# A change to a kernel

A Trainium2 kernel in Tile for eight cores. Each change is traced through the code before it is run; then its result is given, and at the end why.

## The inputs

From the reference program:

~~~python
kernel_name = 'mk_conv_seq_d1_conv_nhwc192_7ff0d2'
~~~

The reference program's inputs, by name, type and shape, before any split over the cores:

~~~text
x: bfloat16 [16, 64, 64, 192]
L0_conv_g1: bfloat16 [192]
L0_conv_b1: bfloat16 [192]
L0_conv_w_qkv: bfloat16 [192, 576]
L0_conv_b_qkv: bfloat16 [576]
L0_conv_rel_pos: bfloat16 [6, 15, 15]
L0_conv_w_proj: bfloat16 [192, 192]
L0_conv_b_proj: bfloat16 [192]
L0_conv_g2: bfloat16 [192]
L0_conv_b2: bfloat16 [192]
L0_conv_w_mlp1: bfloat16 [192, 768]
L0_conv_b_mlp1: bfloat16 [768]
L0_conv_w_mlp2: bfloat16 [768, 192]
L0_conv_b_mlp2: bfloat16 [192]
~~~

## The kernel

This version passes the check below.

~~~python
from contextlib import ExitStack
import ml_dtypes
import numpy as np
from concourse import mybir, bass
from concourse.libnrt import PhysicalAddress, get_dma_mask_from_physical, logical_to_physical_core_id
import concourse.tile as tile
BF = mybir.dt.bfloat16
F32 = mybir.dt.float32
ACTF = mybir.ActivationFunctionType
ALU = mybir.AluOpType
AX = mybir.AxisListType
ENG = mybir.EngineType
NST = 16
NSB = 6
def input_shard_spec():
    return {"x": (("core_a", "core_b", "hbm"), None, None, None)}
def host_tables():
    ident = np.eye(128, dtype=np.float32)
    permf = np.zeros((128, 128), np.float32)
    for c in range(8):
        for gg in range(2):
            for pr in range(8):
                permf[pr * 16 + (2 * c + gg + 1) % 16, c * 16 + gg * 8 + pr] = 1
    permb = np.zeros((128, 128), np.float32)
    for w in range(2):
        for s in range(4):
            for gg in range(2):
                for pr in range(8):
                    permb[w * 64 + s * 16 + gg * 8 + pr, s * 32 + pr * 4 + 2 * w + gg] = 1
    p = np.arange(128)
    lo_r = ((p & 7) < 4).astype(np.float32)
    lo_c = (((p >> 3) & 1) == 0).astype(np.float32)
    w1 = (p >= 64)
    msk = np.stack([lo_r, 1 - lo_r, np.where(w1, lo_c, 1), np.where(w1, 1 - lo_c, 1)], 1).astype(np.float32)
    permr = np.zeros((128, 128), np.float32)
    for w in range(2):
        for s in range(4):
            for gg in range(2):
                for pr in range(8):
                    permr[(7 - 4 * gg - s) * 8 + 7 - pr, w * 64 + s * 16 + gg * 8 + pr] = 1
    return np.concatenate([ident, permf, permb, permr], 1).astype(ml_dtypes.bfloat16), msk
def kernel(tc, ins, outs):
    nc = tc.nc
    x = ins["x"][:, :, :, :]
    out = outs[0][:, :, :, :]
    g1, b1 = ins["L0_conv_g1"], ins["L0_conv_b1"]
    w_qkv, b_qkv = ins["L0_conv_w_qkv"], ins["L0_conv_b_qkv"]
    rel_pos = ins["L0_conv_rel_pos"]
    w_proj, b_proj = ins["L0_conv_w_proj"], ins["L0_conv_b_proj"]
    g2, b2 = ins["L0_conv_g2"], ins["L0_conv_b2"]
    w_m1, b_m1 = ins["L0_conv_w_mlp1"], ins["L0_conv_b_mlp1"]
    w_m2, b_m2 = ins["L0_conv_w_mlp2"], ins["L0_conv_b_mlp2"]
    with ExitStack() as es:
        es.enter_context(nc.allow_non_contiguous_dma(reason="small parameter vectors"))
        es.enter_context(nc.allow_low_precision("bf16 activations"))
        es.enter_context(tc.manual_schedule())
        pers = es.enter_context(tc.tile_pool(name="pers", bufs=1))
        dpool = es.enter_context(tc.tile_pool(name="dram", bufs=1, space=bass.MemoryType.DRAM))
        wk = es.enter_context(tc.tile_pool(name="wk", bufs=2))
        land = [dpool.tile([7, 128, 768], BF, name=f"land{i}") if i < NST - NSB else pers.tile([128, 7, 768], BF, name=f"land{i}") for i in range(NST)]
        xt = [pers.tile([128, 768], BF, name=f"x{i}") for i in range(NST)]
        def rows(i):
            b, r = divmod(i, 8)
            if r < 7:
                return [(0, 128, b, 8 * r + 4, 8)]
            return [(0, 64, b, 60, 4), (64, 64, b, 0, 4)]
        def load(i):
            for p0, n, b, r0, nr in rows(i):
                nc.sync.dma_start(out=xt[i][p0:p0 + n, :], in_=x[b, r0:r0 + nr, :, :].rearrange("r (g s) c -> (r g) (s c)", s=4))
        perm_h, msk_h = host_tables()
        perm_d = nc.inline_tensor(perm_h, name="host_tables_0")
        msk_d = nc.inline_tensor(msk_h, name="host_tables_1")
        one_d = nc.inline_tensor(np.ones((1, NST * 1024), ml_dtypes.bfloat16), name="host_tables_2")
        perms = pers.tile([128, 512], BF, name="perms")
        wq = pers.tile([96, 2, 576], BF, name="wq")
        vecs = pers.tile([96, 4, 2], BF, name="vecs")
        bq = pers.tile([1, 576], BF, name="bq")
        wp = pers.tile([97, 2, 192], BF, name="wp")
        msk = pers.tile([128, 4], F32, name="msk")
        relr = wk.tile([64, 6, 120], BF, name="relr", tag="qk", bufs=2)
        w1 = pers.tile([96, 2, 768], BF, name="w1")
        bm1 = pers.tile([128, 6], BF, name="bm1")
        w2 = pers.tile([128, 6, 192], BF, name="w2")
        b2bc = pers.tile([128, 192], BF, name="b2bc")
        aTa = pers.tile([97, NST, 2, 512], BF, name="aTa")
        aT = [aTa[:, i] for i in range(NST)]
        def half(v):
            return v[:].rearrange("(a p) -> p a", p=96)
        load(0)
        nc.scalar.dma_start(out=wq[:], in_=w_qkv[:, :].rearrange("(a p) n -> p a n", p=96))
        nc.scalar.dma_start(out=vecs[:, 0, :], in_=half(g1))
        nc.scalar.dma_start(out=vecs[:, 1, :], in_=half(b1))
        nc.scalar.dma_start(out=bq[:], in_=b_qkv[:].unsqueeze(0))
        nc.sync.dma_start(out=perms[:], in_=perm_d[:, :])
        load(1)
        rp = rel_pos[:, :, :]
        for cj in range(8):
            src = bass.AP(rp.tensor, rp.offset + cj, [[15, 8], [225, 6], [1, 113]])
            nc.sync.dma_start(out=relr[8 * cj:8 * cj + 8, :, 0:113], in_=src)
        load(2)
        nc.sync.dma_start(out=msk[:], in_=msk_d[:, :])
        load(3)
        nc.sync.dma_start(out=wp[0:96, :, :], in_=w_proj[:, :].rearrange("(a p) n -> p a n", p=96))
        nc.sync.dma_start(out=wp[96:97, 0, :], in_=b_proj[:].unsqueeze(0))
        nc.sync.dma_start(out=aTa[96:97, :, :, :], in_=one_d[:, :].rearrange("p (i a n) -> p i a n", i=NST, a=2))
        for i in range(4, NST):
            load(i)
        nc.sync.dma_start(out=vecs[:, 2, :], in_=half(g2))
        nc.sync.dma_start(out=vecs[:, 3, :], in_=half(b2))
        nc.sync.dma_start(out=w1[:], in_=w_m1[:, :].rearrange("(a p) n -> p a n", p=96))
        nc.sync.dma_start(out=bm1[:], in_=b_m1[:].rearrange("(a p) -> p a", p=128))
        nc.sync.dma_start(out=w2[:], in_=w_m2[:, :].rearrange("(a p) n -> p a n", p=128))
        nc.sync.dma_start(out=b2bc[:], in_=b_m2[:].partition_broadcast(128))
        ident, permf, permb, permr = (perms[:, 128 * k:128 * k + 128] for k in range(4))
        vecf = pers.tile([96, 4, 2], F32, name="vecf")
        wqs = pers.tile([97, 2, 576], BF, name="wqs")
        w1s = w1
        bm1f = pers.tile([128, 6], F32, name="bm1f")
        hTp = [pers.tile([97, 2, 512], BF, name=f"hT{k}") for k in range(2)]
        for h in hTp:
            nc.gpsimd.memset(h[96:97, :, :], 1.0)
        nc.gpsimd.memset(wp[96:97, 1, :], 0.0)
        b1z = pers.tile([96, 2, 97], BF, name="b1z")
        onz = pers.tile([1, 97], BF, name="onz")
        nc.gpsimd.memset(b1z[:], 0.0)
        nc.gpsimd.memset(onz[:], 0.0)
        nc.gpsimd.memset(onz[:, 96:97], 1.0)
        mhalf = pers.tile([128, 4], F32, name="mhalf")
        nc.gpsimd.memset(mhalf[:], -0.5)
        EB = [pers.tile([128, 3, 4, 2, 64], BF, name=f"eb{k}") for k in range(2)]
        NV = 3
        V = [pers.tile([128, 4, 6, 33], BF, name=f"v{i}") for i in range(NV)]
        for v in V:
            nc.gpsimd.memset(v[:, :, :, 32:33], 1.0)
        rb = pers.tile([128, 6, 64], BF, name="rb")
        zr = pers.tile([128, NST, 24], F32, name="zr")
        ones = pers.tile([128, 1], BF, name="ones")
        nc.gpsimd.memset(ones[:], 1.0)
        ot = [pers.tile([128, 768], BF, name="o0")] + xt[1:]
        S = {}
        def setup_qkv(ps):
            nc.vector.tensor_copy(vecf[:, 0:2, :], vecs[:, 0:2, :])
            for a in range(2):
                nc.vector.tensor_scalar(wqs[0:96, a, :], wq[:, a, :], vecf[:, 0, a:a + 1], None, ALU.mult)
            nc.vector.tensor_copy(b1z[:, :, 96], vecs[:, 1, :])
            pq, _ = bank3("pq")
            cols = ((0, 384), (384, 576))
            for j, (c0, c1) in enumerate(cols):
                n = c1 - c0
                for a in range(2):
                    nc.tensor.matmul(pq[j][0:97, 0:n], b1z[:, a, :], wq[:, a, c0:c1], start=(a == 0), stop=False)
                nc.tensor.matmul(pq[j][0:97, 0:n], onz[:], bq[:, c0:c1], start=False, stop=True)
            for j, (c0, c1) in enumerate(cols):
                n = c1 - c0
                nc.scalar.activation(wqs[96:97, 0, c0:c1], pq[j][96:97, 0:n], ACTF.Copy)
                nc.vector.tensor_tensor(wqs[96:97, 1, c0:c1], pq[j][96:97, 0:n], wqs[96:97, 0, c0:c1], ALU.subtract)
        def setup_bias(ps):
            _, rj = bank3("relj")
            relj = rj[:].rearrange("p a n -> p (a n)")[:, 0:768].rearrange("p (h n) -> p h n", h=6)
            for k in range(3):
                nc.tensor.matmul(relj[:, 2 * k:2 * k + 2, 0:113], permr[0:64, :], relr[:, 2 * k:2 * k + 2, 0:113], start=True, stop=True)
            ee = wk.tile([128, 6, 512], BF, name="ee", tag="gl", bufs=2)
            e0, e1, f0, f1 = (ee[:, :, 64 * k:64 * k + 64] for k in range(4))
            for h in range(6):
                for s in range(4):
                    nc.scalar.activation(rb[:, h, s * 16:s * 16 + 16].rearrange("p (g r) -> p g r", g=2),
                                         relj[:, h, 0:120].rearrange("p (r k) -> p r k", k=15)[:, :, s:8:4].rearrange("p r g -> p g r"), ACTF.Copy)
            nc.scalar.activation(e0, rb[:], ACTF.Exp)
            S["e"] = (e0, e1, f0, f1)
        def setup_masks():
            e0, e1, f0, f1 = S["e"]
            for dst, src, r, col in ((e1, e0, 8, 2), (f0, e0, 4, 0), (f1, e1, 4, 0)):
                d = dst.rearrange("p h (q a r) -> p h q a r", a=2, r=r)
                s_ = src.rearrange("p h (q a r) -> p h q a r", a=2, r=r)
                for v in range(2):
                    nc.vector.tensor_scalar(d[:, :, :, v, :], s_[:, :, :, v, :], msk[:, col + v:col + v + 1], None, ALU.mult)
        def setup_table(k, t, eng):
            lo, hi = S["e"][2 * k:2 * k + 2]
            srcT = hi if t == 3 else lo
            eng.tensor_copy(EB[k][:, :, t, :, :], srcT.rearrange("p (b a) i -> p a b i", b=2))
        def setup_mlp(ps):
            nc.vector.tensor_copy(vecf[:, 2:4, :], vecs[:, 2:4, :])
            pm = bank3("pm")[0][0][:, 0:6]
            for m in range(6):
                for a in range(2):
                    nc.tensor.matmul(pm[:, m:m + 1], w1[:, a, 128 * m:128 * m + 128], vecs[:, 3, a:a + 1], start=(a == 0), stop=(a == 1))
            nc.vector.tensor_tensor(bm1f[:], pm, bm1[:], ALU.add)
            for a in range(2):
                nc.vector.tensor_scalar(w1s[:, a, :], w1[:, a, :], vecf[:, 2, a:a + 1], None, ALU.mult)
        ps = es.enter_context(tc.tile_pool(name="ps", bufs=1, space=bass.MemoryType.PSUM))
        half_es = ExitStack()
        half_pool = [half_es.enter_context(tc.tile_pool(name="psa", bufs=1, space=bass.MemoryType.PSUM))]
        slow_pool = []
        def buf(shape, name, fast=True, bufs=2, dt=BF):
            if fast:
                return wk.tile(shape, dt, name=name, tag=name, bufs=bufs)
            return slow_pool[-1].tile(shape, dt, name=name + "_f", tag=name + "_f", bufs=1)
        def ln_stats(key, src, fast=True):
            st = buf([128, 4, 6], "st", fast, dt=F32)
            mv = buf([128, 4, 2], "mv", fast, dt=F32)
            ve = buf([128, 4], "ve", fast, dt=F32)
            rs = buf([128, 4], "rs", fast, dt=F32)
            for s in range(4):
                nc.vector.bn_stats(st[:, s, :], src[:, s, :])
            for s in range(4):
                nc.vector.bn_aggr(mv[:, s, :], st[:, s, :])
            nc.gpsimd.tensor_scalar(ve[:], mv[:, :, 1], 1e-5, None, ALU.add)
            nc.gpsimd.tensor_tensor(rs[:], ve[:], mhalf[:], ALU.pow)
            S[key] = (src, mv, rs)
        def ln_apply(key, on_pool, fast=True):
            src, mv, rs = S.pop(key)
            xn = buf([128, 4, 192], "xn", fast)
            for s in range(4):
                eng = nc.gpsimd if s < on_pool else nc.vector
                eng.tensor_scalar(xn[:, s, :], src[:, s, :], mv[:, s, 0:1], rs[:, s:s + 1], ALU.subtract, ALU.mult)
            S[key] = xn
        def xs_of(i):
            return xt[i][:].rearrange("p (s c) -> p s c", s=4)
        def mm_tile(shape, name):
            return half_pool[-1].tile(shape, F32, name=name, tag="mm", bufs=3)
        def bank3(name):
            if len(half_pool) == 1:
                t = half_pool[0].tile([128, 3, 512], F32, name=name, tag="sc", bufs=2)
                return [t[:, j] for j in range(3)], t
            return [mm_tile([128, 512], name)[:] for _ in range(3)], None
        def a_fwd(i, fast=True):
            xn = S.pop(("a", i))
            pt = ps.tile([96, 2, 512], BF, name="pt", tag="pt", bufs=2)
            for a in range(2):
                pv = pt[:, a, :].rearrange("p (c s q) -> p c s q", c=8, s=4)
                for s in range(4):
                    nc.tensor.transpose(pv[:, :, s, :], xn[:, s, 96 * a:96 * a + 96], permf)
            hT = hTp[i % 2]
            nc.vector.tensor_copy(hT[0:96, :, :], pt[:])
            S["h", i] = hT
        def qk_chunk(dst, hT, m):
            for a in range(2):
                nc.tensor.matmul(dst[0:96, :], wqs[:, a, 96 * m:96 * m + 96], hT[:, a, :], start=(a == 0), stop=(a == 1))
        def a_qkv(i):
            hT = S.pop(("h", i))
            qk = buf([96, 4, 512], "qk")
            banks, whole = bank3("pqk")
            for m in range(3):
                qk_chunk(banks[m], hT, m)
            if whole is not None:
                nc.scalar.activation(qk[:, 0:3, :], whole[0:96, :, :], ACTF.Copy)
            else:
                for m in range(3):
                    nc.scalar.activation(qk[:, m, :], banks[m][0:96, :], ACTF.Copy)
            S["r", i] = (hT, qk)
        def a_kv(i):
            hT, qk = S.pop(("r", i))
            v = V[i % NV]
            banks, whole = bank3("pkv")
            qk_chunk(banks[0], hT, 3)
            for t in range(4):
                for a in range(2):
                    nc.tensor.matmul(banks[1 + t // 2][:, 192 * (t % 2):192 * (t % 2) + 192], hT[:, a, 128 * t:128 * t + 128], wqs[:, a, 384:576], start=(a == 0), stop=(a == 1))
            nc.scalar.activation(qk[:, 3, :], banks[0][0:96, :], ACTF.Copy)
            if whole is not None:
                nc.scalar.activation(v[:, :, :, 0:32].rearrange("p (b t) h d -> p b (t h) d", b=2),
                                     whole[:, 1:3, 0:384].rearrange("p b (n d) -> p b n d", d=32), ACTF.Copy)
            else:
                for th in range(2):
                    nc.scalar.activation(v[:, 2 * th:2 * th + 2, :, 0:32],
                                         banks[1 + th][:, 0:384].rearrange("p (t h d) -> p t h d", t=2, h=6), ACTF.Copy)
            S["q", i] = (qk, v)
        def scores(sc, qk, stat, mov):
            for t in range(4):
                for hb in range(2):
                    for hh in range(3):
                        for w in range(2):
                            c0 = (2 * t + w) * 64
                            o0 = 128 * t + 64 * hb
                            nc.tensor.matmul(sc[hh][64 * w:64 * w + 64, o0:o0 + 64],
                                             qk[32 * hh:32 * hh + 32, stat + hb, c0:c0 + 64],
                                             qk[32 * hh:32 * hh + 32, mov + hb, c0:c0 + 64], start=True, stop=True,
                                             tile_position=(32 * hh, 64 * w))
        def a_scores(i):
            qk, v = S.pop(("q", i))
            banks, sc = bank3("sc")
            scores(banks, qk, 2, 0)
            pe = buf([128, 3, 4, 2, 64], "pe")
            nc.scalar.activation(pe[:].rearrange("p a t b i -> p a (t b i)"), sc[:], ACTF.Exp, scale=float(32 ** -0.5))
            S["s", i] = (v, pe)
        def a_table(i):
            v, pe = S.pop(("s", i))
            pp = buf([128, 3, 4, 2, 64], "pp")
            nc.vector.tensor_tensor(pp[:], pe[:], EB[1 if i % 8 == 7 else 0][:], ALU.mult)
            S["t", i] = (v, pp)
        def a_pv(i, fast=True):
            v, pp = S.pop(("t", i))
            po = [ps.tile([128, 2, 6, 33], F32, name=f"po{k}", tag="pt", bufs=2) for k in range(2)]
            for ph in range(2):
                for tt in range(2):
                    for h in range(6):
                        hb, hh = divmod(h, 3)
                        for w in range(2):
                            k = w ^ ph
                            t = 2 * k + tt
                            nc.tensor.matmul(po[k][64 * w:64 * w + 64, tt, h, :],
                                             pp[64 * w:64 * w + 64, hh, t, hb, :],
                                             v[64 * w:64 * w + 64, t, h, :], start=True, stop=True,
                                             tile_position=(64 * w, 64 * w))
            at = buf([128, 4, 192], "atk")
            for k in range(2):
                z = zr[:, i, 12 * k:12 * k + 12]
                nc.vector.reciprocal(z, po[k][:, :, :, 32])
                zz = z.rearrange("p (t h) -> p t h", t=2)
                nc.vector.tensor_tensor(at[:, 2 * k:2 * k + 2, :].rearrange("p t (h d) -> p t h d", h=6),
                                        po[k][:, :, :, 0:32], zz.unsqueeze(3).to_broadcast([128, 2, 6, 32]), ALU.mult)
            S["p", i] = at
        def a_back(i):
            at = S.pop(("p", i))
            pt = ps.tile([96, 2, 512], BF, name="pt", tag="pt", bufs=2)
            for a in range(2):
                pv = pt[:, a, :].rearrange("p (q g) -> p q g", g=16)
                for t in range(4):
                    nc.tensor.transpose(pv[:, :, 4 * t:4 * t + 4], at[:, t, 96 * a:96 * a + 96], permb)
            d = aT[i][0:96, :, :].rearrange("p a (q g) -> p (a q) g", g=16)
            s_ = pt[:].rearrange("p a (q g) -> p (a q) g", g=16)
            nc.scalar.activation(d[:, :, 1:16], s_[:, :, 0:15], ACTF.Copy)
            nc.scalar.activation(d[:, :, 0:1], s_[:, :, 15:16], ACTF.Copy)
        chk = pers.tile([128, NST * 24 + 1], BF, name="chk")
        def guard_rows(i0, i1):
            zf = zr[:, i0:i1, :].rearrange("p i z -> p (i z)")
            lo = wk.tile([128, (i1 - i0) * 24], BF, name="zlo", tag="zlo", bufs=1)
            nc.vector.tensor_scalar(lo[:], zf, float(2.0 ** -100), None, ALU.is_ge)
            nc.vector.scalar_tensor_tensor(chk[:, 24 * i0:24 * i1], zf, float(2.0 ** 40), lo[:], ALU.is_le, ALU.mult)
        def guard_bias():
            rm = wk.tile([128, 1], F32, name="rm", tag="rm", bufs=1)
            nc.vector.tensor_reduce(rm[:], rb[:].rearrange("p h i -> p (h i)"), AX.X, ALU.max, apply_absolute_value=True)
            nc.vector.tensor_scalar(chk[:, NST * 24:NST * 24 + 1], rm[:], 40.0, None, ALU.is_le)
        def guard_count():
            pc = mm_tile([1, NST * 24 + 1], "pc")
            nc.tensor.matmul(pc[:], ones[:], chk[:], start=True, stop=True)
            S["pc"] = pc
        def guard():
            cnt = wk.tile([1, 1], F32, name="cnt", tag="cnt", bufs=1)
            nc.vector.tensor_reduce(cnt[:], S.pop("pc")[:], AX.X, ALU.min)
            t = wk.tile([1, 1], mybir.dt.int32, name="bad", tag="bad", bufs=1)
            nc.vector.tensor_scalar(t[:], cnt[:], 127.5, None, ALU.is_lt)
            return t
        def guard_flag():
            guard_count()
            bad[0] = guard()
        def diag_transpose(dst, src):
            for f in range(dst.shape[1]):
                for w in range(2):
                    sl = slice(64 * w, 64 * w + 64)
                    nc.tensor.matmul(dst[sl, f, :], src[sl, f, :], ident[sl, sl], start=True, stop=True, tile_position=(64 * w, 64 * w))
        def redo(g):
            with tc.tile_pool(name=f"slow{g}", bufs=1) as sp:
                slow_pool.append(sp)
                rt = mm_tile([128, 6, 64], "rt")
                diag_transpose(rt, rb)
                lb = [sp.tile([128, 3, 2, 64], BF, name=f"lb{k}") for k in range(4)]
                neg = sp.tile([128, 4], F32, name="neg")
                nc.vector.tensor_scalar(neg[:], msk[:], 1.0, 1e30, ALU.subtract, ALU.mult)
                nc.vector.tensor_copy(lb[0][:], rt[:].rearrange("p (b a) i -> p a b i", b=2))
                for dst, src_, r, col in ((1, 0, 8, 2), (2, 0, 4, 0), (3, 1, 4, 0)):
                    d = lb[dst][:].rearrange("p a b (q v r) -> p (a b q) v r", v=2, r=r)
                    s_ = lb[src_][:].rearrange("p a b (q v r) -> p (a b q) v r", v=2, r=r)
                    for v in range(2):
                        nc.vector.tensor_scalar(d[:, :, v, :], s_[:, :, v, :], neg[:, col + v:col + v + 1], None, ALU.add)
                for i in range(8 * g, 8 * g + 8):
                    ln_stats(("a", i), xs_of(i), False)
                    ln_apply(("a", i), 0, False)
                    a_fwd(i, False)
                    a_qkv(i)
                    a_kv(i)
                    qk, v = S.pop(("q", i))
                    sc, _ = bank3("sc")
                    scores(sc, qk, 0, 2)
                    f = wk.tile([128, 3, 4, 128], F32, name="lg", tag="gl", bufs=2)
                    for t in range(4):
                        b_ = lb[(2 if i % 8 == 7 else 0) + (1 if t == 3 else 0)]
                        for hh in range(3):
                            nc.vector.scalar_tensor_tensor(f[:, hh, t, :], sc[hh][:, 128 * t:128 * t + 128], float(32 ** -0.5),
                                                           b_[:, hh].rearrange("p b i -> p (b i)"), ALU.mult, ALU.add)
                    mx = buf([128, 24], "mx", False, dt=F32)
                    fv = f[:].rearrange("p a t (b i) -> p (a t b) i", b=2)
                    nc.vector.tensor_reduce(mx[:], fv, AX.X, ALU.max)
                    nc.vector.tensor_tensor(fv, fv, mx[:].unsqueeze(2).to_broadcast([128, 24, 64]), ALU.subtract)
                    pe = buf([128, 3, 4, 2, 64], "pe")[:].rearrange("p a t b i -> p (a t b) i")
                    nc.scalar.activation(pe, fv, ACTF.Exp)
                    pp = buf([128, 3, 4, 2, 64], "pp")
                    for hh, sct in enumerate(bank3("sct")[0]):
                        diag_transpose(sct.rearrange("p (f i) -> p f i", i=64), pe[:, 8 * hh:8 * hh + 8, :])
                        nc.vector.tensor_copy(pp[:, hh].rearrange("p t b i -> p (t b i)"), sct)
                    S["t", i] = (v, pp)
                    a_pv(i, False)
                    a_back(i)
                slow_pool.pop()
        bad = {}
        def b_proj(i, fast=True):
            xs = xs_of(i)
            xm = buf([128, 4, 192], "xm", fast)
            if len(half_pool) > 1:
                pp_ = [mm_tile([128, 2, 192], "ppr")[:] for _ in range(2)]
            else:
                pp_ = [b_[:, 0:384].rearrange("p (s c) -> p s c", s=2) for b_ in bank3("ppr")[0][0:2]]
            for s in range(4):
                for a in range(2):
                    nc.tensor.matmul(pp_[s // 2][:, s % 2, :], aT[i][:, a, 128 * s:128 * s + 128], wp[:, a, :], start=(a == 0), stop=(a == 1))
            for th in range(2):
                nc.vector.tensor_tensor(xm[:, 2 * th:2 * th + 2, :], pp_[th], xs[:, 2 * th:2 * th + 2, :], ALU.add)
            S["m", i] = xm
        def b_stats(i, fast=True):
            xm = S.pop(("m", i))
            ln_stats(("b", i), xm, fast)
            xb = buf([128, 4, 192], "xb", fast, bufs=4)
            nc.gpsimd.tensor_tensor(xb[:], xm[:], b2bc[:].unsqueeze(1).to_broadcast([128, 4, 192]), ALU.add)
            S["x", i] = xb
        def b_fwd(i, fast=True):
            xn = S.pop(("b", i))
            pt = ps.tile([96, 2, 512], BF, name="pt", tag="pt", bufs=2)
            for a in range(2):
                for s in range(4):
                    nc.tensor.transpose(pt[:, a, 128 * s:128 * s + 128], xn[:, s, 96 * a:96 * a + 96], ident)
            hT = hTp[i % 2]
            nc.vector.tensor_copy(hT[0:96, :, :], pt[:])
            S["h", i] = hT
        def b_mlp(up, down, fast=True, mid=None):
            if up is not None:
                hT = S.pop(("h", up))
                gl = buf([128, 6, 512], "gl")
                S["g", up] = gl
            if down is not None:
                g_, xb = S.pop(("g", down)), S.pop(("x", down))
                o = ot[down][:].rearrange("p (s c) -> p s c", s=4)
            def chunk(m):
                if up is None:
                    return
                pg = half_pool[-1].tile([128, 512], F32, name="pg", tag="pg", bufs=3)
                for a in range(2):
                    nc.tensor.matmul(pg[:], w1s[:, a, 128 * m:128 * m + 128], hT[0:96, a, :], start=(a == 0), stop=(a == 1))
                nc.scalar.activation(gl[:, m, :], pg[:], ACTF.Gelu, bias=bm1f[:, m:m + 1])
            chunk(0)
            chunk(1)
            for s in range(4):
                if down is not None:
                    if s % 2 == 0:
                        p2 = mm_tile([128, 2, 192], "p2")
                    for m in range(6):
                        nc.tensor.matmul(p2[:, s % 2, :], g_[:, m, 128 * s:128 * s + 128], w2[:, m, :], start=(m == 0), stop=(m == 5))
                    if s % 2:
                        nc.vector.tensor_tensor(o[:, s - 1:s + 1, :], p2[:], xb[:, s - 1:s + 1, :], ALU.add)
                chunk(s + 2)
                if mid is not None and s == 0:
                    mid()
        def redo_all():
            for g in range(2):
                redo(g)
            with tc.tile_pool(name="slowb", bufs=1) as sp:
                slow_pool.append(sp)
                live = dict(S)
                for i in range(4):
                    b_proj(i, False)
                    b_stats(i, False)
                    if i:
                        nc.vector.tensor_copy(live["x", i][:], S["x", i][:])
                    if i == 3:
                        for dst, src_ in zip(live["b", 3], S["b", 3]):
                            nc.vector.tensor_copy(dst[:], src_[:])
                        break
                    ln_apply(("b", i), 0, False)
                    if i == 2:
                        nc.vector.tensor_copy(live["b", 2][:], S["b", 2][:])
                        continue
                    b_fwd(i, False)
                    b_mlp(i, None, False)
                    if i == 1:
                        nc.vector.tensor_copy(live["g", 1][:], S["g", 1][:])
                    else:
                        b_mlp(None, 0)
                S.clear()
                S.update(live)
                slow_pool.pop()
        def fallback():
            flag = nc.values_load(bad[0][0:1, 0:1], min_val=0, max_val=1)
            with tc.If(flag > 0):
                redo_all()
        def gather(i, receive):
            for arm in tc.SwitchCoreId([ENG.Pool, ENG.SP], n=256):
                rank = arm.logical % 8
                base = arm.logical - rank
                ph0 = logical_to_physical_core_id(base, arm.node_id_4)
                if rank == 0 and receive:
                    tot = 0
                    for r in range(1, 8):
                        phr = logical_to_physical_core_id(base + r, arm.node_id_4)
                        tot += get_dma_mask_from_physical(phr, ph0).bit_count()
                    if i == 0:
                        cc.wait_entry_barrier(synchronizes=[land[0][:]])
                    for p0, n, b, r0, nr in rows(i):
                        nc.sync.dma_start(out=out[b, r0:r0 + nr, :, :].rearrange("r (g s) c -> (r g) (s c)", s=4), in_=ot[i][p0:p0 + n, :])
                    cc.wait_inc(cc.sems[i], tot, acquire=[land[i][:]])
                    for p0, n, b, r0, nr in rows(i):
                        dst = out[2:16, r0:r0 + nr, :, :].rearrange("(k b) r (g s) c -> k b (r g) (s c)", b=2, s=4)[:, b]
                        if i >= NST - NSB:
                            nc.sync.dma_start(out=dst.rearrange("k p f -> p k f"), in_=land[i][p0:p0 + n, :, :])
                            continue
                        nc.sync.dma_start(out=dst, in_=land[i][:, p0:p0 + n, :])
                elif rank and not receive:
                    pa = PhysicalAddress.from_phys(ph0, node_id=arm.node_id_4)
                    cc.remote_dma(land[i][rank - 1] if i < NST - NSB else land[i][:, rank - 1, :], ot[i][:], remote_sem=cc.sems[i],
                                  pid=pa.pnc, routing_id=pa.rid,
                                  dma_engine_mask=get_dma_mask_from_physical(arm.pa.phys, ph0))
        def ok(i):
            return 0 <= i < NST
        cc = None
        LAG = NST
        ln_stats(("a", 0), xs_of(0))
        setup_qkv(ps)
        for k in range(1, LAG + NST + 4):
            kb = k - LAG
            if kb == 0:
                cc = es.enter_context(tc.collective(replica_groups=[list(range(8))], shared_outs=[l[:] for l in land], sems=NST))
            if ok(k - 2):
                a_fwd(k - 2)
            if ok(k - 5):
                a_back(k - 5)
            if ok(k - 4):
                a_table(k - 4)
            if kb == 4:
                fallback()
            if ok(k - 3):
                a_scores(k - 3)
            if ok(k - 1):
                ln_apply(("a", k - 1), 3 if k > 3 else 0)
            if ok(k):
                ln_stats(("a", k), xs_of(k))
            if k == 1:
                setup_bias(ps)
            if ok(kb - 4):
                gather(kb - 4, False)
                gather(kb - 4, True)
            if kb == 3:
                a_pv(k - 4)
                guard_rows(11, NST)
            if ok(kb - 2):
                b_fwd(kb - 2)
            if ok(kb - 1):
                ln_apply(("b", kb - 1), 0)
            if ok(kb):
                b_proj(kb)
            if ok(k - 2):
                a_qkv(k - 2)
            if ok(k - 4) and kb != 3:
                a_pv(k - 4)
            if ok(k - 2):
                a_kv(k - 2)
            if k == 3:
                for t in range(4):
                    setup_table(0, t, nc.vector)
            if 4 <= k < 8:
                setup_table(1, k - 4, nc.gpsimd)
            if k == 2:
                setup_masks()
            if k == 6:
                setup_mlp(ps)
            if k == 9:
                guard_bias()
            if k == 13:
                guard_rows(0, 8)
            if k == 15:
                guard_rows(8, 11)
            if ok(kb):
                b_stats(kb)
            if kb == 2:
                half_es.close()
                half_pool.append(es.enter_context(tc.tile_pool(name="psb", bufs=1, space=bass.MemoryType.PSUM, reuse_waits="tile")))
            if ok(kb - 2) or ok(kb - 3):
                b_mlp(kb - 2 if ok(kb - 2) else None, kb - 3 if ok(kb - 3) else None, mid=guard_flag if kb == 3 else None)
~~~

## The check

Each version is built for the chip and then run in the instruction-level simulator with its race detector on. The run must end, and the outputs must be finite and agree with the reference within bounds. A version can fail by a data race, a semaphore race, a deadlock, NaN or inf, wrong values, a read of memory that it has not written, or a refusal by the build. The simulator fills memory that was never written with NaN and refuses most reads of bytes that still belong to an earlier tile. Tile gives a tile its slot at its first write; tiles of one tag take their slots in the order in which the code first writes them, while other ready work may be reordered; a deadlock over slots is found when the kernel is built.

## Change 1, to the kernel above

~~~diff
--- before.py
+++ after.py
@@ -73,12 +73,15 @@
         one_d = nc.inline_tensor(np.ones((1, NST * 1024), ml_dtypes.bfloat16), name="host_tables_2")
         perms = pers.tile([128, 512], BF, name="perms")
         wq = pers.tile([96, 2, 576], BF, name="wq")
-        vecs = pers.tile([96, 4, 2], BF, name="vecs")
+        vecs = pers.tile([96, 2, 2], BF, name="vecs")
         bq = pers.tile([1, 576], BF, name="bq")
         wp = pers.tile([97, 2, 192], BF, name="wp")
         msk = pers.tile([128, 4], F32, name="msk")
         relr = wk.tile([64, 6, 120], BF, name="relr", tag="qk", bufs=2)
-        w1 = pers.tile([96, 2, 768], BF, name="w1")
+        w1 = pers.tile([128, 768], BF, name="w1")
+        w1b = pers.tile([128, 3, 128], BF, name="w1b")
+        vec2 = pers.tile([128, 2, 2], BF, name="vec2")
+        vec2f = pers.tile([128, 2], F32, name="vec2f")
         bm1 = pers.tile([128, 6], BF, name="bm1")
         w2 = pers.tile([128, 6, 192], BF, name="w2")
         b2bc = pers.tile([128, 192], BF, name="b2bc")
@@ -105,18 +108,21 @@
         nc.sync.dma_start(out=aTa[96:97, :, :, :], in_=one_d[:, :].rearrange("p (i a n) -> p i a n", i=NST, a=2))
         for i in range(4, NST):
             load(i)
-        nc.sync.dma_start(out=vecs[:, 2, :], in_=half(g2))
-        nc.sync.dma_start(out=vecs[:, 3, :], in_=half(b2))
-        nc.sync.dma_start(out=w1[:], in_=w_m1[:, :].rearrange("(a p) n -> p a n", p=96))
+        for j, v_ in enumerate((g2, b2)):
+            nc.sync.dma_start(out=vec2[:, j, 0:1], in_=v_[0:128].unsqueeze(1))
+            for r in range(2):
+                nc.sync.dma_start(out=vec2[64 * r:64 * r + 64, j, 1:2], in_=v_[128:192].unsqueeze(1))
+        nc.sync.dma_start(out=w1[:], in_=w_m1[0:128, :])
+        for r in range(2):
+            nc.sync.dma_start(out=w1b[64 * r:64 * r + 64, :, :], in_=w_m1[128:192, :].rearrange("p (j r n) -> p j r n", j=3, r=2)[:, :, r, :])
         nc.sync.dma_start(out=bm1[:], in_=b_m1[:].rearrange("(a p) -> p a", p=128))
         nc.sync.dma_start(out=w2[:], in_=w_m2[:, :].rearrange("(a p) n -> p a n", p=128))
         nc.sync.dma_start(out=b2bc[:], in_=b_m2[:].partition_broadcast(128))
         ident, permf, permb, permr = (perms[:, 128 * k:128 * k + 128] for k in range(4))
-        vecf = pers.tile([96, 4, 2], F32, name="vecf")
+        vecf = pers.tile([96, 2, 2], F32, name="vecf")
         wqs = pers.tile([97, 2, 576], BF, name="wqs")
-        w1s = w1
         bm1f = pers.tile([128, 6], F32, name="bm1f")
-        hTp = [pers.tile([97, 2, 512], BF, name=f"hT{k}") for k in range(2)]
+        hTp = [pers.tile([128, 2, 512], BF, name=f"hT{k}") for k in range(2)]
         for h in hTp:
             nc.gpsimd.memset(h[96:97, :, :], 1.0)
         nc.gpsimd.memset(wp[96:97, 1, :], 0.0)
@@ -179,14 +185,17 @@
             srcT = hi if t == 3 else lo
             eng.tensor_copy(EB[k][:, :, t, :, :], srcT.rearrange("p (b a) i -> p a b i", b=2))
         def setup_mlp(ps):
-            nc.vector.tensor_copy(vecf[:, 2:4, :], vecs[:, 2:4, :])
-            pm = bank3("pm")[0][0][:, 0:6]
+            nc.vector.tensor_copy(vec2f[:], vec2[:, 0, :])
+            pm = [b_[:, 0:3] for b_ in bank3("pm")[0][0:2]]
             for m in range(6):
-                for a in range(2):
-                    nc.tensor.matmul(pm[:, m:m + 1], w1[:, a, 128 * m:128 * m + 128], vecs[:, 3, a:a + 1], start=(a == 0), stop=(a == 1))
-            nc.vector.tensor_tensor(bm1f[:], pm, bm1[:], ALU.add)
-            for a in range(2):
-                nc.vector.tensor_scalar(w1s[:, a, :], w1[:, a, :], vecf[:, 2, a:a + 1], None, ALU.mult)
+                r, j = m % 2, m // 2
+                sl = slice(64 * r, 64 * r + 64)
+                nc.tensor.matmul(pm[r][:, j:j + 1], w1[:, 128 * m:128 * m + 128], vec2[:, 1, 0:1], start=True, stop=False)
+                nc.tensor.matmul(pm[r][:, j:j + 1], w1b[sl, j, :], vec2[sl, 1, 1:2], start=False, stop=True, tile_position=(64 * r, 0))
+            for r in range(2):
+                nc.vector.tensor_tensor(bm1f[:].rearrange("p (j r) -> p j r", r=2)[:, :, r], pm[r], bm1[:].rearrange("p (j r) -> p j r", r=2)[:, :, r], ALU.add)
+            nc.vector.tensor_scalar(w1[:], w1[:], vec2f[:, 0:1], None, ALU.mult)
+            nc.vector.tensor_scalar(w1b[:], w1b[:], vec2f[:, 1:2], None, ALU.mult)
         ps = es.enter_context(tc.tile_pool(name="ps", bufs=1, space=bass.MemoryType.PSUM))
         half_es = ExitStack()
         half_pool = [half_es.enter_context(tc.tile_pool(name="psa", bufs=1, space=bass.MemoryType.PSUM))]
@@ -232,10 +241,12 @@
                     nc.tensor.transpose(pv[:, :, s, :], xn[:, s, 96 * a:96 * a + 96], permf)
             hT = hTp[i % 2]
             nc.vector.tensor_copy(hT[0:96, :, :], pt[:])
+            if not fast:
+                nc.gpsimd.memset(hT[96:97, :, :], 1.0)
             S["h", i] = hT
         def qk_chunk(dst, hT, m):
             for a in range(2):
-                nc.tensor.matmul(dst[0:96, :], wqs[:, a, 96 * m:96 * m + 96], hT[:, a, :], start=(a == 0), stop=(a == 1))
+                nc.tensor.matmul(dst[0:96, :], wqs[:, a, 96 * m:96 * m + 96], hT[0:97, a, :], start=(a == 0), stop=(a == 1))
         def a_qkv(i):
             hT = S.pop(("h", i))
             qk = buf([96, 4, 512], "qk")
@@ -255,7 +266,7 @@
             qk_chunk(banks[0], hT, 3)
             for t in range(4):
                 for a in range(2):
-                    nc.tensor.matmul(banks[1 + t // 2][:, 192 * (t % 2):192 * (t % 2) + 192], hT[:, a, 128 * t:128 * t + 128], wqs[:, a, 384:576], start=(a == 0), stop=(a == 1))
+                    nc.tensor.matmul(banks[1 + t // 2][:, 192 * (t % 2):192 * (t % 2) + 192], hT[0:97, a, 128 * t:128 * t + 128], wqs[:, a, 384:576], start=(a == 0), stop=(a == 1))
             nc.scalar.activation(qk[:, 3, :], banks[0][0:96, :], ACTF.Copy)
             if whole is not None:
                 nc.scalar.activation(v[:, :, :, 0:32].rearrange("p (b t) h d -> p b (t h) d", b=2),
@@ -414,12 +425,13 @@
             S["x", i] = xb
         def b_fwd(i, fast=True):
             xn = S.pop(("b", i))
-            pt = ps.tile([96, 2, 512], BF, name="pt", tag="pt", bufs=2)
-            for a in range(2):
-                for s in range(4):
-                    nc.tensor.transpose(pt[:, a, 128 * s:128 * s + 128], xn[:, s, 96 * a:96 * a + 96], ident)
+            pt = ps.tile([128, 2, 512], BF, name="pt", tag="pt", bufs=2)
+            for s in range(4):
+                nc.tensor.transpose(pt[:, 0, 128 * s:128 * s + 128], xn[:, s, 0:128], ident)
+            for s in range(4):
+                nc.tensor.transpose(pt[:, 1, 128 * s:128 * s + 128], xn[:, s, 128:192].unsqueeze(1).to_broadcast([128, 2, 64]), ident)
             hT = hTp[i % 2]
-            nc.vector.tensor_copy(hT[0:96, :, :], pt[:])
+            nc.vector.tensor_copy(hT[:], pt[:])
             S["h", i] = hT
         def b_mlp(up, down, fast=True, mid=None):
             if up is not None:
@@ -429,15 +441,20 @@
             if down is not None:
                 g_, xb = S.pop(("g", down)), S.pop(("x", down))
                 o = ot[down][:].rearrange("p (s c) -> p s c", s=4)
-            def chunk(m):
+            def pair(j):
                 if up is None:
                     return
-                pg = half_pool[-1].tile([128, 512], F32, name="pg", tag="pg", bufs=3)
-                for a in range(2):
-                    nc.tensor.matmul(pg[:], w1s[:, a, 128 * m:128 * m + 128], hT[0:96, a, :], start=(a == 0), stop=(a == 1))
-                nc.scalar.activation(gl[:, m, :], pg[:], ACTF.Gelu, bias=bm1f[:, m:m + 1])
-            chunk(0)
-            chunk(1)
+                pg = [half_pool[-1].tile([128, 512], F32, name="pg", tag="pg", bufs=3) for _ in range(2)]
+                for r in range(2):
+                    m = 2 * j + r
+                    nc.tensor.matmul(pg[r][:], w1[:, 128 * m:128 * m + 128], hT[:, 0, :], start=True, stop=False)
+                for r in range(2):
+                    sl = slice(64 * r, 64 * r + 64)
+                    nc.tensor.matmul(pg[r][:], w1b[sl, j, :], hT[sl, 1, :], start=False, stop=True, tile_position=(64 * r, 0))
+                for r in range(2):
+                    m = 2 * j + r
+                    nc.scalar.activation(gl[:, m, :], pg[r][:], ACTF.Gelu, bias=bm1f[:, m:m + 1])
+            pair(0)
             for s in range(4):
                 if down is not None:
                     if s % 2 == 0:
@@ -446,7 +463,8 @@
                         nc.tensor.matmul(p2[:, s % 2, :], g_[:, m, 128 * s:128 * s + 128], w2[:, m, :], start=(m == 0), stop=(m == 5))
                     if s % 2:
                         nc.vector.tensor_tensor(o[:, s - 1:s + 1, :], p2[:], xb[:, s - 1:s + 1, :], ALU.add)
-                chunk(s + 2)
+                if s % 2 == 0:
+                    pair(s // 2 + 1)
                 if mid is not None and s == 0:
                     mid()
         def redo_all():
@@ -519,7 +537,7 @@
                 cc = es.enter_context(tc.collective(replica_groups=[list(range(8))], shared_outs=[l[:] for l in land], sems=NST))
             if ok(k - 2):
                 a_fwd(k - 2)
-            if ok(k - 5):
+            if ok(k - 5) and kb != 3:
                 a_back(k - 5)
             if ok(k - 4):
                 a_table(k - 4)
@@ -538,6 +556,7 @@
                 gather(kb - 4, True)
             if kb == 3:
                 a_pv(k - 4)
+                a_back(k - 5)
                 guard_rows(11, NST)
             if ok(kb - 2):
                 b_fwd(kb - 2)
@@ -571,5 +590,8 @@
             if kb == 2:
                 half_es.close()
                 half_pool.append(es.enter_context(tc.tile_pool(name="psb", bufs=1, space=bass.MemoryType.PSUM, reuse_waits="tile")))
-            if ok(kb - 2) or ok(kb - 3):
+            if kb == NST + 1:
+                b_mlp(None, kb - 3)
+                b_mlp(kb - 2, None)
+            elif ok(kb - 2) or ok(kb - 3):
                 b_mlp(kb - 2 if ok(kb - 2) else None, kb - 3 if ok(kb - 3) else None, mid=guard_flag if kb == 3 else None)
~~~

### Trace

1. Hunks in order.
   - `vecs` shrinks to [96,2,2]. `w1` becomes [128,768]. New tiles are `w1b` [128,3,128], `vec2` [128,2,2] and `vec2f` [128,2].
   - Loads for g2, b2 and `w_m1` are split at row 128, with the 64-row tail of g2 and b2 loaded twice.
   - `vecf` shrinks, the alias `w1s` goes, and `hTp` grows to 128 partitions.
   - `setup_mlp` uses two banks and row tiles.
   - `a_fwd` gains a memset of row 96 when slow. `qk_chunk` and `a_kv` read `hT[0:97]`.
   - `b_fwd` transposes 128 channels, then a doubled 64.
   - `chunk(m)` becomes `pair(j)` with two `pg` tiles.
   - `a_back(14)` moves after `a_pv(15)` at kb=3.
   - `b_mlp` splits in two at kb=17.

2. Shrunk tiles: is an old index left? `vecs` is used at 0, 1, `0:2` and `[:, 1, :]`; `vecf` at `0:2` and 0. Indices 2 and 3 were used only in the removed loads and in `setup_mlp`, now rewritten. `w1s` occurred in `setup_mlp` and `chunk`, both replaced. No stale name remains.

3. Space per partition: `w1` goes from 3072 B to 1536 B and `w1b` adds 768 B. The vectors are a few bytes, and `hTp` keeps 2048 B per partition. The total falls.

4. Loads: who writes each new byte?
   - `vec2[:, j, 0:1]` gets 128 elements. `vec2[64r:64r+64, j, 1:2]` for r=0,1 fills column 1 on all 128 partitions.
   - `w1b[64r:64r+64]` gets rows 128..191 viewed `p j r n`, so element (j,r,n) is column 256j+128r+n. That is column block m=2j+r, because 3·2·128=768.
   - All of `w1b` is written: the upper half holds odd m and the lower half even m. The DMAs have matching shapes, [64,3,128] on both sides.

5. `setup_mlp` at k=6. `half_pool` has length 1, so `bank3` gives one three-bank tile and `pm[0]`, `pm[1]` are columns 0:3 of separate banks.
   - m=0: K=128 into bank 0 column 0 with start, then K=64 rows 0..63 with `tile_position=(0, 0)` into the same column.
   - m=1: bank 1, second half on rows 64..127.
   - m=5: r=1, j=2, column 2 of bank 1.
   - Does a start destroy an open group? The Trainium skill's PSUM page says `first_mm` clears bits of the bank, not data. When m=2 starts in bank 0, the group of m=0 is closed, so its data stays.
   - Could different row tiles hit one bank at once? Row tile 0 writes only bank 0 and row tile 64 only bank 1. The K=128 matmuls use every row, so they share array rows with either tile.

6. The bias: `bm1f[:].rearrange("p (j r) -> p j r", r=2)[:, :, r]` is [128,3], matching `pm[r]` and the same view of `bm1`. The two adds cover all six columns. The add has one PSUM input and one SBUF input. The in-place scales of `w1` and `w1b` come after the matmuls that read the unscaled weights, and Tile orders that write after the reads. `vec2f` columns 0 and 1 hold g2[0:128] and g2[128:192] twice, matching the rows of `w1` and `w1b`.

7. Row 96 of `hT`: `b_fwd` now copies all 128 partitions and destroys the ones. Is there a later attention read? The last `a_fwd(15)`, `a_qkv(15)` and `a_kv(15)` run at k=17 (kb=1); the first `b_fwd(0)` is at kb=2. On the normal path row 96 is intact while needed. In `redo`, `a_fwd(i, False)` runs the memset of row 96 before the matmuls, ordered by tile dependencies. On the normal path rows 97..127 are unwritten during attention, and in both paths reads are `hT[0:97, ...]` with `wqs` of 97 partitions. This closes.

8. Does `redo_all` clobber a live `hT`? At kb=4 the fallback precedes `b_fwd(2)`. `S["h", 1]` was popped by `b_mlp` at kb=3, so none is live.

9. `b_fwd` transposes: `pt` [128,2,512] bf16 is 2048 B, one bank, same tag and slot size. The first four take 128 channels. The last four take `xn[:, s, 128:192]` broadcast to [128,2,64]: 128 stationary columns, column q being channel 128+q%64.
   - Is a stationary operand with a zero step legal? Partitions come from dim 0 and later dims are element steps, as the Trainium skill's SBUF page states, so the pattern is expressible. Output partitions are 128, equal to 2·64. The skill names no ban on a repeated source for TensorE; a builder shape check is not printed. An exact-transpose check is unlikely here, since `a_fwd` already writes a three-dimensional `pv` from a two-dimensional input.
   - All 128 rows of both halves of `pt` are written before the copy.

10. `pair(j)`: pair(0) takes pg slots 0,1; pair(1) slots 2,0; pair(2) slots 1,2. Slot 0's reuse waits for the Gelu of m=0, already queued and needing only finished matmuls. No cycle appears.
    - In each pair: start into pg[0], start into pg[1], then tile (0,0) adds to pg[0] and tile (64,0) to pg[1]. The two row tiles can run together, but their banks differ.
    - Operands: `w1b[sl, j, :]` and `hT[sl, 1, :]` both start at 64r, matching `tile_position`. Output is 128 partitions from 0, N=512, one bank.
    - Sum: channels 0..127 plus 128..191, the full 192 for m=2j+r.
    - pair(0), then s=0 gives pair(1) and s=2 gives pair(2): six chunks, all of `gl`. `mid` still follows s=0 and takes an `mm` slot of three.

11. `a_back(14)` at kb=3 (k=19): `at(14)` and `at(15)` are both live, with tag `atk` bufs=2, so both fit. The `pt` tag order becomes po0, po1, then `pt`, which waits for the DVE reads of po0, queued earlier in `a_pv`. Those reads need only PE work already issued. `a_back(15)` stays at kb=4 before the fallback. `aT[14]` is first read by `b_proj(14)` at kb=14. `guard_rows(11, NST)` still follows `a_pv(15)`, so `zr` is written.

12. kb=17: `b_mlp(None, 14)` pops g and x of 14; `pair` returns at once. `b_mlp(15, None)` then allocates `gl` and pops h of 15. kb=18 runs down=15; kb=19 gathers 15. Every pop has its producer.

13. Weighing: no fault follows from the steps. The riskiest new access is the concurrent row-tile pair into PSUM, closed by `pg[r]` giving each row tile its own bank. The doubled stationary operand of `b_fwd` is the remaining builder risk. The forecast is a pass.

Verdict before the run: it passes the check (chance of passing: 81 in 100).

### Result

The version was refused by the build.

~~~text
AssertionError: matmul: the stationary operand (lhsT) lowers to [[768, 128], [0, 2], [1, 64]], which must be a [K, M] pattern with exactly one free dimension (got 3 dims including the partition dim); slice or rearrange lhsT so its free dims merge (the compiler back end: "RHS AP can only have one free dimension")
~~~

## Why change 1 failed

Another version passed the same check. Against the failing version:

~~~diff
--- before.py
+++ after.py
@@ -109,12 +109,13 @@
         for i in range(4, NST):
             load(i)
         for j, v_ in enumerate((g2, b2)):
-            nc.sync.dma_start(out=vec2[:, j, 0:1], in_=v_[0:128].unsqueeze(1))
             for r in range(2):
-                nc.sync.dma_start(out=vec2[64 * r:64 * r + 64, j, 1:2], in_=v_[128:192].unsqueeze(1))
-        nc.sync.dma_start(out=w1[:], in_=w_m1[0:128, :])
+                nc.sync.dma_start(out=vec2[:, j, r:r + 1], in_=v_[64 * r:64 * r + 128].unsqueeze(1))
         for r in range(2):
-            nc.sync.dma_start(out=w1b[64 * r:64 * r + 64, :, :], in_=w_m1[128:192, :].rearrange("p (j r n) -> p j r n", j=3, r=2)[:, :, r, :])
+            cols = w_m1[:, :].rearrange("p (j r n) -> p j r n", j=3, r=2)[:, :, r, :]
+            nc.sync.dma_start(out=w1[:].rearrange("p (j r n) -> p j r n", j=3, r=2)[:, :, r, :], in_=cols[64 * r:64 * r + 128])
+            rest = 128 * (1 - r)
+            nc.sync.dma_start(out=w1b[rest // 2:rest // 2 + 64, :, :], in_=cols[rest:rest + 64])
         nc.sync.dma_start(out=bm1[:], in_=b_m1[:].rearrange("(a p) -> p a", p=128))
         nc.sync.dma_start(out=w2[:], in_=w_m2[:, :].rearrange("(a p) n -> p a n", p=128))
         nc.sync.dma_start(out=b2bc[:], in_=b_m2[:].partition_broadcast(128))
@@ -189,13 +190,17 @@
             pm = [b_[:, 0:3] for b_ in bank3("pm")[0][0:2]]
             for m in range(6):
                 r, j = m % 2, m // 2
-                sl = slice(64 * r, 64 * r + 64)
-                nc.tensor.matmul(pm[r][:, j:j + 1], w1[:, 128 * m:128 * m + 128], vec2[:, 1, 0:1], start=True, stop=False)
-                nc.tensor.matmul(pm[r][:, j:j + 1], w1b[sl, j, :], vec2[sl, 1, 1:2], start=False, stop=True, tile_position=(64 * r, 0))
+                q0 = 64 * (1 - r)
+                sl = slice(q0, q0 + 64)
+                nc.tensor.matmul(pm[r][:, j:j + 1], w1[:, 128 * m:128 * m + 128], vec2[:, 1, r:r + 1], start=True, stop=False)
+                nc.tensor.matmul(pm[r][:, j:j + 1], w1b[sl, j, :], vec2[sl, 1, 1 - r:2 - r], start=False, stop=True, tile_position=(q0, 0))
             for r in range(2):
                 nc.vector.tensor_tensor(bm1f[:].rearrange("p (j r) -> p j r", r=2)[:, :, r], pm[r], bm1[:].rearrange("p (j r) -> p j r", r=2)[:, :, r], ALU.add)
-            nc.vector.tensor_scalar(w1[:], w1[:], vec2f[:, 0:1], None, ALU.mult)
-            nc.vector.tensor_scalar(w1b[:], w1b[:], vec2f[:, 1:2], None, ALU.mult)
+            for r in range(2):
+                w = w1[:].rearrange("p (j r n) -> p j r n", j=3, r=2)[:, :, r, :]
+                nc.vector.tensor_scalar(w, w, vec2f[:, r:r + 1], None, ALU.mult)
+                sl = slice(64 * r, 64 * r + 64)
+                nc.vector.tensor_scalar(w1b[sl], w1b[sl], vec2f[sl, r:r + 1], None, ALU.mult)
         ps = es.enter_context(tc.tile_pool(name="ps", bufs=1, space=bass.MemoryType.PSUM))
         half_es = ExitStack()
         half_pool = [half_es.enter_context(tc.tile_pool(name="psa", bufs=1, space=bass.MemoryType.PSUM))]
@@ -426,10 +431,9 @@
         def b_fwd(i, fast=True):
             xn = S.pop(("b", i))
             pt = ps.tile([128, 2, 512], BF, name="pt", tag="pt", bufs=2)
-            for s in range(4):
-                nc.tensor.transpose(pt[:, 0, 128 * s:128 * s + 128], xn[:, s, 0:128], ident)
-            for s in range(4):
-                nc.tensor.transpose(pt[:, 1, 128 * s:128 * s + 128], xn[:, s, 128:192].unsqueeze(1).to_broadcast([128, 2, 64]), ident)
+            for r in range(2):
+                for s in range(4):
+                    nc.tensor.transpose(pt[:, r, 128 * s:128 * s + 128], xn[:, s, 64 * r:64 * r + 128], ident)
             hT = hTp[i % 2]
             nc.vector.tensor_copy(hT[:], pt[:])
             S["h", i] = hT
@@ -447,10 +451,11 @@
                 pg = [half_pool[-1].tile([128, 512], F32, name="pg", tag="pg", bufs=3) for _ in range(2)]
                 for r in range(2):
                     m = 2 * j + r
-                    nc.tensor.matmul(pg[r][:], w1[:, 128 * m:128 * m + 128], hT[:, 0, :], start=True, stop=False)
+                    nc.tensor.matmul(pg[r][:], w1[:, 128 * m:128 * m + 128], hT[:, r, :], start=True, stop=False)
                 for r in range(2):
-                    sl = slice(64 * r, 64 * r + 64)
-                    nc.tensor.matmul(pg[r][:], w1b[sl, j, :], hT[sl, 1, :], start=False, stop=True, tile_position=(64 * r, 0))
+                    q0 = 64 * (1 - r)
+                    sl = slice(q0, q0 + 64)
+                    nc.tensor.matmul(pg[r][:], w1b[sl, j, :], hT[sl, 1 - r, :], start=False, stop=True, tile_position=(q0, 0))
                 for r in range(2):
                     m = 2 * j + r
                     nc.scalar.activation(gl[:, m, :], pg[r][:], ACTF.Gelu, bias=bm1f[:, m:m + 1])
~~~

The rule comes from the message: a matmul's stationary operand must be [K, M] with exactly one free dimension. In `b_fwd` the second group of transposes takes `xn[:, s, 128:192].unsqueeze(1).to_broadcast([128, 2, 64])`, and the message names it as `lhsT`. `xn` is [128, 4, 192], so a partition row is 768 elements, and the operand lowers to [[768, 128], [0, 2], [1, 64]].

Two free dimensions merge only if the outer step equals the inner run, 64·1 = 64. The broadcast's step is 0, so three dimensions remain and the assertion fires. In the printed order the first such call is likely `b_fwd(0)`, at kb = 2; the message does not name the call.

The repair's third hunk uses `xn[:, s, 64 * r:64 * r + 128]`, one contiguous run of 128, so half 0 holds channels 0..127 and half 1 holds 64..191. The other hunks make the arithmetic fit. For r = 0 the missing channels 128..191 lie in half 1 at partitions 64..127; for r = 1 the missing 0..63 lie in half 0 at partitions 0..63. Hence `q0 = 64 * (1 - r)`, `hT[sl, 1 - r, :]`, and the reloaded `w1`, `w1b` and `vec2`. This cures the cause: no stationary operand is a broadcast any more, and each has one free dimension.

On a chip. The build refuses this version, so no program exists and nothing reaches a chip.

The trace in hindsight. Step 9 reached the right operand and asked the right question, then closed it wrongly. It wrote "The skill names no ban on a repeated source for TensorE" and took that as permission.

Its support, that `a_fwd` "already writes a three-dimensional `pv` from a two-dimensional input", concerns the transpose's output, not its stationary input, so it says nothing about `lhsT`. That a pattern is expressible as element steps also does not show that the builder accepts it for this operand.

The printed code gave a warning: every stationary operand in the passing kernel, such as `xn[:, s, 96 * a:96 * a + 96]`, `qk[32 * hh:32 * hh + 32, stat + hb, c0:c0 + 64]` and `at[:, t, 96 * a:96 * a + 96]`, has one free run. The broadcast was the first with two.

Step 13 named the builder risk, yet ranked the row-tile banks above it. The passing version keeps the structure of the banks, slots and `hT` row 96.

To carry over. When a change feeds a transpose or matmul (outside `perf_mode=DoubleRow`) a broadcast or rearranged stationary operand, write its lowered [step, count] list: unless the free dimensions merge into one, as a step of 0 over a run of 64 does not, the build refuses it.
